# A change to a kernel

A Trainium2 kernel in raw Bass. Each change is traced through the code before it is run; then its result is given, and at the end why.

## The inputs

From the reference program:

~~~python
kernel_name = 'mk_cond_resid_d2_seqx_r8_1a7272'
~~~

The reference program's inputs, by name, type and shape:

~~~text
x: float32 [32, 32, 256]
cond_2048: float32 [32, 256]
L1_cond_ada_w: float32 [256, 1536]
L1_cond_ada_b: float32 [1536]
L1_cond_qkv_w: float32 [256, 6144]
L1_cond_qkv_b: float32 [6144]
L1_cond_out_w: float32 [2048, 256]
L1_cond_out_b: float32 [256]
L1_cond_ffn_w1: float32 [256, 1024]
L1_cond_ffn_b1: float32 [1024]
L1_cond_ffn_w2: float32 [1024, 256]
L1_cond_ffn_b2: float32 [256]
~~~

## The kernel

This version passes the check below. Parts that the changes do not touch are left out, as marked.

~~~python
from contextlib import ExitStack
import concourse.bass as bass
from concourse import mybir
F32 = mybir.dt.float32
F32R = mybir.dt.float32r
ALU = mybir.AluOpType
ACT = mybir.ActivationFunctionType
AX_X = mybir.AxisListType.X
P = 128
HALVES = 2
EPS = 1e-6
def cond_resid_block_kernel(nc, x, cond, ada_w, ada_b, qkv_w, qkv_b, out_w, out_b,
                            ffn_w1, ffn_b1, ffn_w2, ffn_b2, out):
    B, T, C = x.shape
    TOK = B * T
    CT = C // P
    INNER = out_w.shape[0]
    NH = INNER // P
    GH = 4
    NG = NH // GH
    HT = TOK // HALVES
    HB = B // HALVES
    TG = HT // P
    QB = P // T
    MLP = ffn_w1.shape[1]
    MT = MLP // P
    ADA = ada_w.shape[1] // P
    SCALE = float(P) ** -0.5
    PIECE = 512
    UNIT_BANKS = 2 * GH + TG
    assert T == 32 and HT == PIECE and GH * P == PIECE and CT == 2 and MT == 8
    B_QKV, B_ADA = 0, 3 * NH
    B_OUT = B_ADA + ADA
    B_F1 = B_OUT + CT
    B_F2 = B_F1 + MT
    NBIAS = B_F2 + CT
    SHIFT1, SCALE1, GATE1, SHIFT2, SCALE2, GATE2 = range(6)
    ADA1 = 2 * CT
    CHUNKS = [(0, HT // 2), (HT // 2, HT // 2), (HT, HT)]
    NC = len(CHUNKS)
    XCH = HT // 2
    NX = TOK // XCH
    XB_B = XCH // T
    SLOTS = C // QB
    CBLK = SLOTS // NX
    NORMS = CHUNKS + [(0, HT), (HT, HT)]
    with ExitStack() as ctx:
        def sb(name, shape, dt=F32):
            return ctx.enter_context(nc.sbuf_tensor(name, shape, dt))
        def sem(name):
            return ctx.enter_context(nc.semaphore(name))
# ... lines 52 to 56 left out
        raw = sb("raw", [P, 8 * PIECE])
        wh = sb("wh", [P, 8 * PIECE], F32R)
        wl = sb("wl", [P, 8 * PIECE], F32R)
        pool = sb("pool", [P, 16 * PIECE])
        with nc.sbuf_tensor("conv_out", [P, SLOTS, B], F32) as conv_out:
            pass
        pt = sb("pt", [P, HALVES, GH, TG, P])
        with nc.sbuf_tensor("adaw", [P, CT, ada_w.shape[1]], F32) as adaw:
# ... lines 65 to 68 left out
        pe_ = sb("pexp", [P, PIECE])
        pn = sb("pnorm", [P, PIECE])
        ident = sb("ident", [P, P])
        pick = sb("pick", [P, 2, CT, T])
        zrows = sb("zrows", [T - 1, C])
        ones = sb("ones", [P, P])
        rows = sb("rows", [NBIAS, P])
        crow = sb("crow", [B, C])
        bT = sb("bT", [P, NBIAS])
# ... lines 78 to 84 left out
        rs = sb("rs", [P, TG])
        mhalf = sb("mhalf", [P, TG])
        vt = sb("vt", [P, TG, T])
        with nc.sbuf_tensor("toep", [P, QB, T, SLOTS], F32) as toep:
            pass
        hh = sb("hh", [P, MT, HT], F32R)
        hl = sb("hl", [P, MT, HT], F32R)
        q_sb = pool[:, 0:2048].rearrange("p (h t) -> p h t", h=GH)
        k_sb = pool[:, 2048:4096].rearrange("p (h t) -> p h t", h=GH)
        v_sb = pool[:, 4096:8192].rearrange("p (s g n) -> p s g n", s=HALVES, g=TG)
        xtok = pool[:, 6144:8192].rearrange("p (n c) -> p n c", c=C)
        xq = pool[:, 0:2048].rearrange("p (s i n) -> p s i n", s=SLOTS, i=QB)
        hf = q_sb
        sq2 = k_sb
        otok = v_sb
        banks = [ctx.enter_context(nc.psum_tensor(f"bank{i}", [P, 512], F32)) for i in range(8)]
        PB, S_BANK, OB, YB = banks[0:3], banks[3], banks[4:6], banks[6:8]
        XB, CB = PB + YB[0:1], [S_BANK, OB[0], OB[1], YB[1]]
        cond_pad = nc.dram_tensor("cond_padded", [QB, 2 * T - 1, SLOTS], F32)
        def pad_rows(r0, r1):
            return bass.AP(cond_pad, r0 * SLOTS, [[SLOTS, r1 - r0], [(2 * T - 1) * SLOTS, QB], [1, SLOTS]])
        SPREAD_BY_ACT = [(i, g) for g in range(QB) for i in range(QB)][1::3]
        s_x = [sem(f"x_half{n}_loaded") for n in range(HALVES)]
        s_toep = sem("toeplitz_loaded")
        s_tz = (sem("toeplitz_zeroed_by_vector"), sem("toeplitz_zeroed_by_gpsimd"))
        s_xq = (sem("x_by_channel_by_scalar"), sem("x_by_channel_by_vector"))
        s_zr, s_pad = sem("zero_rows_set"), sem("cond_padded_written")
        s_row = [sem("cond_loaded"), sem("biases_loaded")]
        s_adaw = [sem("adaw_first_loaded"), sem("adaw_rest_loaded")]
        s_raw = [sem(f"raw_{n}_loaded") for n in ("q", "k", "v", "o")]
        s_const, s_id0, s_zero = sem("constants_set"), sem("ident_zeroed"), sem("pt_zeroed")
        s_condt, s_cond = sem("cond_transposed"), sem("cond_copied")
        s_bt, s_btc = sem("biases_transposed"), sem("biases_copied")
# ... lines 118 to 121 left out
        s_xc = (sem("xc_copied_by_scalar"), sem("xc_copied_by_vector"))
        s_adap, s_adat = sem("ada_product"), sem("ada_steps")
# ... lines 124 to 126 left out
        s_sc, s_mod, s_x1f = sem("ln_scaled"), sem("ln_normed"), sem("x1_full")
        s_hi, s_lo = sem("x1_high"), sem("x1_low")
        s_whi, s_wlo = sem("weights_high"), sem("weights_low")
        s_proj, s_ev = sem("projections"), sem("projections_copied")
        s_s, s_mx, s_sd, s_e = sem("scores"), sem("score_max"), sem("scores_less_max"), sem("exps")
        s_sum, s_rc, s_pn, s_pt = sem("exp_sums"), sem("sum_recips"), sem("probs"), sem("probs_transposed")
        s_pv, s_ohi, s_olo = sem("attn_out"), sem("attn_out_high"), sem("attn_out_low")
# ... lines 134 to 140 left out
        def part(t, ct, span):
            return t[:, ct, span[0]:span[0] + span[1]]
        def half(t, ct, n):
            return part(t, ct, (n * HT, HT))
        def by_batch(ap):
            return ap.rearrange("p (b t) -> p b t", t=T)
        def ada(chunk, ct, span):
            b0, nb = span[0] // T, span[1] // T
            return adaT[:, CT * chunk + ct, b0:b0 + nb].unsqueeze(2).to_broadcast([P, nb, T])
        def ln_in(n, ct):
            return part(xc if n < NC else yacc, ct, NORMS[n])
        def ln_c(n, ct):
            return part(yacc if n < NC else x0, ct, NORMS[n])
# ... lines 154 to 156 left out
            return half(x0, ct, 1) if n == NC else sq2[:, ct, :]
        STAT_BANK = [S_BANK, OB[0], OB[1], YB[0], OB[0]]
        RSTD_BANK = [S_BANK, OB[0], OB[1], S_BANK, OB[0]]
        ADA_PARTS = [(0, ADA1), (ADA1, ADA)]
        ADA_BANKS = [YB[1], YB[1]]
        ADA_STEPS = [1, 3]
        ALL, FRONT, BACK = slice(0, HT), slice(0, HT // 2), slice(HT // 2, HT)
        FFN2_PIECES = [(0, 0, YB[0][:, ALL], ALL), (0, 1, YB[1][:, ALL], ALL), (1, 0, YB[0][:, ALL], ALL),
                       (1, 1, YB[1][:, FRONT], FRONT), (1, 1, PB[0][:, FRONT], BACK)]
        out_v = out.rearrange("(n q) t c -> (q t) n c", q=QB)
        x_v = x.rearrange("(n q) t c -> (q t) n c", q=QB)
        qkv_v = qkv_w.rearrange("(k p) n -> p k n", p=P)
        block = ctx.enter_context(nc.Block())
        @block.sync
        def _(sp):
            def load_adaw(i, c0, c1):
                sp.dma_start(adaw[:, :, c0:c1], ada_w.rearrange("(k p) n -> p k n", p=P)[:, :, c0:c1])\
                    .then_inc(s_adaw[i], 16)
            def load_group(hg):
                for i in range(3):
                    if not isinstance(hg, int):
                        sp.wait_ge(s_wlo, hg * 8 - 8 + 2 * i + 2)
                    sp.dma_start(raw[:, 1024 * i:1024 * (i + 1)].rearrange("p (k n) -> p k n", k=CT),
                                 qkv_v[:, :, bass.ds(hg * PIECE + i * INNER, PIECE)]).then_inc(s_raw[i], 16)
                if not isinstance(hg, int):
                    sp.wait_ge(s_wlo, hg * 8)
                sp.dma_start(raw[:, 3072:4096].rearrange("p (h n) -> p h n", h=GH),
                             out_w[bass.ds(hg * PIECE, PIECE), :].rearrange("(h p) n -> p h n", p=P))\
                    .then_inc(s_raw[3], 16)
            for n in range(HALVES):
                sp.dma_start(xtok[:, 4 * n:4 * n + 4, :], x_v[:, 4 * n:4 * n + 4, :]).then_inc(s_x[n], 16)
            sp.wait_ge(s_pad, 32)
            for g in (0, 2, 1, 3):
                sp.wait_ge(s_tz[g // 2], g % 2 + 1)
                sp.dma_start(toep[T * g:T * (g + 1), g, :, :].rearrange("p u s -> p (u s)"),
                             bass.AP(cond_pad, g * (2 * T - 1) * SLOTS, [[SLOTS, T], [1, T * SLOTS]]))\
                    .then_inc(s_toep, 16)
            load_adaw(0, 0, ADA1 * P)
            load_adaw(1, ADA1 * P, ADA * P)
            load_group(0)
            with sp.Fori(1, NG) as hg:
                load_group(hg)
            w1_v = ffn_w1.rearrange("(k p) n -> p k n", p=P)
            w2_v = ffn_w2.rearrange("(k p) n -> p k n", p=P)
            for i in range(4):
                sp.wait_ge(s_wlo, 8 * (NG - 1) + 2 * i + 2)
                dst = raw[:, 1024 * i:1024 * (i + 1)]
                if i < 2:
                    sp.dma_start(dst, w1_v[:, i, :]).then_inc(s_raw[i], 16)
                else:
                    sp.dma_start(dst.rearrange("p (k n) -> p k n", k=4), w2_v[:, 4 * (i - 2):4 * (i - 1), :])\
                        .then_inc(s_raw[i], 16)
            for n in range(2 * HALVES):
                sp.wait_ge(s_fe[n % 2], n // 2 + 1)
                sp.dma_start(out_v[:, 2 * n:2 * n + 2, :],
                             otok[:, 0, n, :].rearrange("p (m c) -> p m c", c=C)).then_inc(s_out, 16)
            sp.wait_ge(s_out, 16 * 2 * HALVES)
        @block.gpsimd
        def _(g):
            g.memset(ident[:, :], 0.0).then_inc(s_id0, 1)
            g.wait_ge(s_id0, 1)
            g.affine_select(out=ident[:, :], in_=ident[:, :], compare_op=ALU.not_equal, fill=1.0,
                            base=0, pattern=[[-1, P]], channel_multiplier=1).then_inc(s_const, 1)
            g.memset(ones[:, :], 1.0 / C).then_inc(s_const, 1)
            g.memset(mhalf[:, :], -0.5).then_inc(s_const, 1)
            g.memset(pick[:, :, :, :], 0.0).then_inc(s_id0, 1)
            g.wait_ge(s_id0, 2)
            g.affine_select(out=pick[:, :, :, :], in_=pick[:, :, :, :], compare_op=ALU.not_equal, fill=1.0,
                            base=1 - T, pattern=[[-T, 2], [-2 * T, CT], [1, T]], channel_multiplier=1)\
                .then_inc(s_const, 1)
            for q in (2, 3):
                g.memset(toep[:, q, :, :], 0.0).then_inc(s_tz[1], 1)
            g.wait_ge(s_const, 4)
            def low_parts(hg, pieces):
                for p in pieces:
                    cols = slice(PIECE * p, PIECE * (p + 1))
                    g.wait_ge(s_whi, hg * 8 + (p + 1))
                    g.tensor_tensor(wl[:, cols], raw[:, cols], wh[:, cols].bitcast(F32), ALU.subtract)\
                        .then_inc(s_wlo, 1)
            def rstd(n):
                nt = NORMS[n][1] // P
                g.wait_ge(s_ve, n + 1)
                g.tensor_tensor(rs[:, 0:nt], ve[:, 0:nt], mhalf[:, 0:nt], ALU.pow).then_inc(s_rs, 1)
            rstd(0)
            low_parts(0, range(0, 4))
            rstd(1)
            low_parts(0, range(4, 6))
            g.wait_ge(s_sel, NX)
            g.memset(pt[:, :, :, :, :], 0.0).then_inc(s_zero, 1)
            rstd(2)
            low_parts(0, range(6, 8))
            low_parts(1, range(0, 6))
            with g.Fori(1, NG - 1) as hg:
                low_parts(hg, range(6, 8))
                low_parts(hg + 1, range(0, 6))
            low_parts(NG - 1, range(6, 8))
            low_parts(NG, range(0, 4))
            rstd(3)
            low_parts(NG, range(4, 8))
            def hidden_low(n, m):
                g.wait_ge(s_hhi, MT * n + m + 1)
                g.tensor_tensor(hl[:, m, :], hf[:, m % 4, :], hh[:, m, :].bitcast(F32), ALU.subtract)\
                    .then_inc(s_hlo[0], 1)
            for m in (0, 2, 4):
                hidden_low(0, m)
            rstd(4)
            hidden_low(0, 6)
            for m in (0, 2, 4, 6):
                hidden_low(1, m)
        @block.scalar
        def _(a):
            a.dma_start(crow[:, :], cond).then_inc(s_row[0], 16)
            a.dma_start(pad_rows(0, T), cond.rearrange("k (g s) -> k g s", g=QB)).then_inc(s_pad, 16)
            a.wait_ge(s_zr, 1)
            a.dma_start(pad_rows(T, 2 * T - 1), zrows[:, :].rearrange("k (g s) -> k g s", g=QB)).then_inc(s_pad, 16)
            for at, src in ((B_QKV, qkv_b), (B_ADA, ada_b), (B_OUT, out_b), (B_F1, ffn_b1), (B_F2, ffn_b2)):
                n = src.shape[0] // P
                a.dma_start(rows[at:at + n, :], src.rearrange("(n p) -> n p", p=P)).then_inc(s_row[1], 16)
            def high_parts(hg, pieces):
                first = isinstance(hg, int) and hg == 0
                for p in pieces:
                    cols = slice(PIECE * p, PIECE * (p + 1))
                    if p % 2 == 0:
                        a.wait_ge(s_raw[p // 2], hg * 16 + 16)
                        if not first:
                            if p < 6:
                                a.wait_ge(s_proj, hg * 24 - 8 + 4 * (p // 2))
                            else:
                                a.wait_ge(s_y, hg * 4)
                    a.activation(wh[:, cols], raw[:, cols], ACT.Copy).then_inc(s_whi, 1)
            a.wait_ge(s_const, 3)
            a.activation(rs[:, :], mhalf[:, :], ACT.Copy)
            def conv_copy(k):
                a.wait_ge(s_cv, k + 1)
                a.activation(conv_out[:, CBLK * k:CBLK * (k + 1), :],
                             CB[k][:, :].rearrange("p (s b) -> p s b", b=B), ACT.Copy).then_inc(s_co[0], 1)
            def xc_copy(n):
                a.wait_ge(s_sel, n + 1)
                a.activation(xc[:, :, XCH * n:XCH * (n + 1)],
                             XB[n][:, :].rearrange("p (k t) -> p k t", k=CT), ACT.Copy).then_inc(s_xc[0], 1)
            def group_biases(hg, first, count):
                if not (isinstance(hg, int) and hg == 0):
                    if first == 0:
                        a.wait_ge(s_ev, hg * 24)
                    else:
                        a.wait_ge(s_ohi, hg * 8)
                    a.sem_inc(s_bgfree, 1)
                if isinstance(hg, int) and hg == 0:
                    a.wait_ge(s_btc, 1)
                src = bT[:, B_QKV:B_QKV + 3 * NH].rearrange("p (w g h) -> p w g h", w=3, g=NG)
                a.activation(bg[:, first:first + count, :], src[:, first:first + count, bass.ds(hg, 1), :]
                             .rearrange("p w g h -> p w (g h)"), ACT.Copy).then_inc(s_bg, 1)
            def squares(n):
                for ct in range(CT):
                    a.wait_ge(s_xm, CT * n + ct + 1)
                    a.activation(ln_sq(n, ct), ln_c(n, ct), ACT.Square).then_inc(s_sq, 1)
            def x1_high(n):
                for ct in range(CT):
                    a.wait_ge(s_x1f, CT * n + ct + 1)
                    a.activation(part(x1h, ct, NORMS[n]), ln_c(n, ct), ACT.Copy).then_inc(s_hi, 1)
            for n in range(HALVES):
                a.wait_ge(s_x[n], 16)
            for i, g in SPREAD_BY_ACT:
                a.activation(xq[T * g:T * (g + 1), :, i, :],
                             xtok[T * i:T * (i + 1), :, SLOTS * g:SLOTS * (g + 1)].rearrange("p n s -> p s n"),
                             ACT.Copy).then_inc(s_xq[0], 1)
            a.wait_ge(s_bt, 1)
            a.activation(bT[:, :], CB[2][:, 0:NBIAS], ACT.Copy).then_inc(s_btc, 1)
            conv_copy(0)
            conv_copy(2)
            xc_copy(0)
            squares(0)
            xc_copy(2)
            group_biases(0, 0, 3)
            high_parts(0, range(0, 2))
            squares(1)
            high_parts(0, range(2, 4))
            x1_high(0)
            high_parts(0, range(4, 6))
            def evac(hg, u, j):
                a.wait_ge(s_proj, hg * 24 + (12 * u + j + 1))
                src = PB[j % 3][:, :]
                if j < 2 * GH:
                    dst = (q_sb if j < GH else k_sb)[:, j % GH, :]
                    a.activation(dst, src, ACT.Identity, bias=bg[:, j // GH, j % GH:j % GH + 1])\
                        .then_inc(s_ev, 1)
                else:
                    a.activation(v_sb[:, u, j - 2 * GH, :], src, ACT.Copy).then_inc(s_ev, 1)
# ... lines 345 to 357 left out
            def exps(hg, u):
                a.wait_ge(s_sd, hg * 2 + (u + 1))
                a.activation(pe_[:, :], sd[:, :], ACT.Exp, scale=SCALE).then_inc(s_e, 1)
# ... lines 361 to 441 left out
            for n in range(HALVES):
                a.wait_ge(s_ft, 2 * n + 2)
                a.activation(otok[:, 0, 2 * n + 1, :], OB[1][:, :], ACT.Copy).then_inc(s_fe[1], 1)
        @block.vector
        def _(v):
            v.memset(zrows[:, :], 0.0).then_inc(s_zr, 1)
            for q in (0, 1):
                v.memset(toep[:, q, :, :], 0.0).then_inc(s_tz[0], 1)
            v.wait_ge(s_condt, 1)
            v.tensor_copy(condT[:, :, :], CB[3][:, 0:CT * B].rearrange("p (k b) -> p k b", k=CT))\
                .then_inc(s_cond, 1)
            def conv_copy(k):
                v.wait_ge(s_cv, k + 1)
                v.tensor_copy(conv_out[:, CBLK * k:CBLK * (k + 1), :],
                              CB[k][:, :].rearrange("p (s b) -> p s b", b=B)).then_inc(s_co[1], 1)
            def xc_copy(n):
                v.wait_ge(s_sel, n + 1)
                v.tensor_copy(xc[:, :, XCH * n:XCH * (n + 1)],
                              XB[n][:, :].rearrange("p (k t) -> p k t", k=CT)).then_inc(s_xc[1], 1)
            def xc_ready(n):
                if n != 1:
# ... lines 463 to 465 left out
            def centre(n):
                v.wait_ge(s_mean, n + 1)
                if n < NC:
                    xc_ready(n)
                else:
                    v.wait_ge(s_in, CT * (n - NC + 1))
                for ct in range(CT):
                    v.tensor_tensor(ln_c(n, ct), ln_in(n, ct), STAT_BANK[n][:, 0:NORMS[n][1]], ALU.subtract)\
                        .then_inc(s_xm, 1)
            def scale_up(n):
                for ct in range(CT):
                    v.wait_ge(s_sq, CT * n + ct + 1)
                    c = by_batch(ln_c(n, ct))
                    v.tensor_tensor(c, c, ada(SCALE1 if n < NC else SCALE2, ct, NORMS[n]), ALU.mult)\
                        .then_inc(s_sc, 1)
            def var_eps(n):
                v.wait_ge(s_var, n + 1)
                if n < 2:
                    nt = NORMS[n][1] // P
                    v.tensor_scalar(ve[:, 0:nt], STAT_BANK[n][:, 0:nt], EPS, None, ALU.add).then_inc(s_ve, 1)
                else:
                    v.transpose(vt[:, :, :], STAT_BANK[n][:, 0:P].rearrange("p (k r) -> p k r", r=T))\
                        .then_inc(s_vt, 1)
                    v.wait_ge(s_vt, n - 1)
                    v.tensor_scalar(ve[:, :], vt[:, :, 0:1].rearrange("p k r -> p (k r)"), EPS, None, ALU.add)\
                        .then_inc(s_ve, 1)
            def norm(n):
                v.wait_ge(s_rb, n + 1)
                v.wait_ge(s_sc, CT * (n + 1))
                for ct in range(CT):
                    v.tensor_tensor(ln_c(n, ct), ln_c(n, ct), RSTD_BANK[n][:, 0:NORMS[n][1]], ALU.mult)\
                        .then_inc(s_mod, 1)
            def shift(n):
                for ct in range(CT):
                    v.wait_ge(s_mod, CT * n + ct + 1)
                    c = by_batch(ln_c(n, ct))
                    v.tensor_tensor(c, c, ada(SHIFT1 if n < NC else SHIFT2, ct, NORMS[n]), ALU.add)\
                        .then_inc(s_x1f, 1)
            def x1_low(n):
                for ct in range(CT):
                    v.wait_ge(s_hi, CT * n + ct + 1)
                    v.tensor_tensor(part(x1l, ct, NORMS[n]), ln_c(n, ct),
                                    part(x1h, ct, NORMS[n]).bitcast(F32), ALU.subtract).then_inc(s_lo, 1)
            def modulation(i):
                (m0, m1), n = ADA_PARTS[i], ADA_PARTS[i][1] - ADA_PARTS[i][0]
                v.wait_ge(s_adap, i + 1)
                v.tensor_tensor(adaT[:, m0:m1, :], ADA_BANKS[i][:, 0:n * B].rearrange("p (m b) -> p m b", b=B),
                                bT[:, B_ADA + m0:B_ADA + m1].unsqueeze(2).to_broadcast([P, n, B]),
                                ALU.add).then_inc(s_adat, 1)
            def one_plus(i, scale):
                v.wait_ge(s_adat, ADA_STEPS[i])
                sc = adaT[:, CT * scale:CT * (scale + 1), :]
                v.tensor_scalar(sc, sc, 1.0, None, ALU.add).then_inc(s_adat, 1)
                v.wait_ge(s_adat, ADA_STEPS[i] + 1)
            def softmax_front(hg, u):
                scores = S_BANK[:, :].rearrange("p (n k) -> p n k", k=T)
                v.wait_ge(s_s, hg * 2 + (u + 1))
                v.tensor_reduce(mx[:, :], scores, AX_X, ALU.max).then_inc(s_mx, 1)
                v.wait_ge(s_mx, hg * 2 + (u + 1))
                v.tensor_tensor(sd[:, :].rearrange("p (n k) -> p n k", k=T), scores,
                                mx[:, :].unsqueeze(2).to_broadcast([P, GH * TG, T]), ALU.subtract)\
                    .then_inc(s_sd, 1)
# ... lines 528 to 544 left out
            def softmax_back(hg, u):
                softmax_probs(hg, u)
                softmax_transpose(hg, u)
# ... lines 548 to 555 left out
            def add_y(hg, prev, first=False):
                hn = prev % 2
                for ct in range(CT):
                    v.wait_ge(s_y, hg * 4 + (2 * prev + ct + 1))
                    if first:
                        v.tensor_copy(half(yacc, ct, hn), YB[ct][:, :]).then_inc(s_ya, 1)
                    else:
                        v.wait_ge(s_ya, hg * 4 + (2 * prev + ct - 3))
                        v.tensor_tensor(half(yacc, ct, hn), half(yacc, ct, hn), YB[ct][:, :], ALU.add)\
                            .then_inc(s_ya, 1)
            def unit(hg, u, first_y=False):
                o_low(hg, u - 1, range(GH))
                add_y(hg, u - 1, first_y)
                softmax_front(hg, u)
                softmax_back(hg, u)
            for n in range(HALVES):
                v.wait_ge(s_x[n], 16)
            for g in range(QB):
                for i in range(QB):
                    if (i, g) not in SPREAD_BY_ACT:
                        v.tensor_copy(xq[T * g:T * (g + 1), :, i, :],
                                      xtok[T * i:T * (i + 1), :, SLOTS * g:SLOTS * (g + 1)]
                                      .rearrange("p n s -> p s n")).then_inc(s_xq[1], 1)
            conv_copy(1)
            conv_copy(3)
            xc_copy(1)
            centre(0)
            v.wait_ge(s_btc, 1)
            modulation(0)
            one_plus(0, SCALE1)
            scale_up(0)
            var_eps(0)
            centre(1)
            norm(0)
            shift(0)
            x1_low(0)
            scale_up(1)
            var_eps(1)
            xc_copy(3)
            norm(1)
            shift(1)
            x1_low(1)
            centre(2)
            modulation(1)
            one_plus(1, SCALE2)
            scale_up(2)
            var_eps(2)
            norm(2)
# ... lines 604 to 651 left out
            def hidden_low(n, m):
                v.wait_ge(s_hhi, MT * n + m + 1)
                v.tensor_tensor(hl[:, m, :], hf[:, m % 4, :], hh[:, m, :].bitcast(F32), ALU.subtract)\
                    .then_inc(s_hlo[1], 1)
# ... lines 656 to 679 left out
            def store_copy(n):
                v.wait_ge(s_ft, 2 * n + 1)
                v.tensor_copy(otok[:, 0, 2 * n, :], S_BANK[:, :]).then_inc(s_fe[0], 1)
# ... lines 683 to 692 left out
        def _(pe):
            pe.wait_ge(s_const, 1)
            pe.wait_ge(s_row[0], 16)
            for ct in range(CT):
                m = pe.transpose(CB[3][:, B * ct:B * (ct + 1)], crow[:, ct * P:(ct + 1) * P], ident[0:B, 0:B])
            m.then_inc(s_condt, 1)
            for n in range(NX):
                pe.wait_ge(s_x[n // 2], 16)
                for i in range(2 * CT):
                    ct, t = divmod(i, 2)
                    pe.matmul(XB[n][:, P * i:P * (i + 1)], xtok[:, 2 * n + t, ct * P:(ct + 1) * P], ident[:, :],
                              start=(i == 0), stop=False, is_transpose=True, skip_group_check=True)
            pe.wait_ge(s_row[1], 16 * 5)
            pe.transpose(CB[2][:, 0:NBIAS], rows[:, :], ident[0:NBIAS, 0:NBIAS]).then_inc(s_bt, 1)
            def conv(k):
                if k == 2:
                    pe.wait_ge(s_btc, 1)
                if k == 3:
                    pe.wait_ge(s_cond, 1)
                for s in range(CBLK):
                    c = CBLK * k + s
                    for j in range(QB):
                        m = pe.matmul(CB[k][T * j:T * (j + 1), B * s:B * (s + 1)], toep[:, j, :, c],
                                      xq[:, c, :, :].rearrange("p i n -> p n i"), start=True, stop=True)
                m.then_inc(s_cv, 1)
            def turn(n):
                if n == 0:
                    pe.wait_ge(s_co[0], 2)
                    pe.wait_ge(s_co[1], 2)
                    pe.wait_ge(s_const, 4)
                tiles = XB[n][:, :].rearrange("p (k b t) -> p k b t", k=CT, b=XB_B)
                for b in range(XB_B):
                    for q in range(QB):
                        s0 = T * (q % 2)
                        m = pe.matmul(tiles[T * q:T * (q + 1), :, b, :], conv_out[:, s0:s0 + T, XB_B * n + b],
                                      pick[:, q // 2, :, :], start=False, stop=(b == XB_B - 1), skip_group_check=True)
                m.then_inc(s_sel, 1)
            pe.wait_ge(s_toep, 16 * QB)
            pe.wait_ge(s_xq[0], len(SPREAD_BY_ACT))
            pe.wait_ge(s_xq[1], QB * QB - len(SPREAD_BY_ACT))
            for k in range(NX):
                conv(k)
            def mean(n):
                if n >= NC:
                    pe.wait_ge(s_in, CT * (n - NC + 1))
                if n in (0, 2):
                    pe.wait_ge(s_xc[0], n // 2 + 1)
                if n in (1, 2):
                    pe.wait_ge(s_xc[1], n)
                for ct in range(CT):
                    m = pe.matmul(STAT_BANK[n][:, 0:NORMS[n][1]], ones[:, :], ln_in(n, ct),
                                  start=(ct == 0), stop=(ct == CT - 1))
                m.then_inc(s_mean, 1)
            def var(n):
                pe.wait_ge(s_sq, CT * (n + 1))
                if n < 2:
                    for t in range(NORMS[n][1] // P):
                        for ct in range(CT):
                            m = pe.matmul(STAT_BANK[n][:, t:t + 1], ln_sq(n, ct)[:, t * P:(t + 1) * P],
                                          ones[:, 0:1], start=(ct == 0), stop=(ct == CT - 1))
                else:
                    for ct in range(CT):
                        for t in range(TG):
                            m = pe.matmul(STAT_BANK[n][T * t:T * (t + 1), 0:P], ones[:, 0:T],
                                          ln_sq(n, ct)[:, t * P:(t + 1) * P], start=(ct == 0), stop=(ct == CT - 1))
                m.then_inc(s_var, 1)
            def spread(n):
                pe.wait_ge(s_rs, n + 1)
                for k in range(NORMS[n][1] // P):
                    if n < 2:
                        dst = RSTD_BANK[n][:, k * P:(k + 1) * P]
                    else:
                        dst = RSTD_BANK[n][:, :].rearrange("p (t k r) -> p k t r", t=TG, r=T)[:, k]
                    m = pe.matmul(dst, rs[:, k:k + 1].to_broadcast([P, P]), ident[:, :], start=True, stop=True)
                m.then_inc(s_rb, 1)
            def modulation(i):
                m0, m1 = ADA_PARTS[i]
                for c in range(m0, m1):
                    for kt in range(CT):
                        m = pe.matmul(ADA_BANKS[i][:, (c - m0) * B:(c - m0 + 1) * B],
                                      adaw[:, kt, c * P:(c + 1) * P], condT[:, kt, :],
                                      start=(kt == 0), stop=(kt == CT - 1))
                m.then_inc(s_adap, 1)
            turn(0)
            turn(1)
            mean(0)
            pe.wait_ge(s_adaw[0], 16)
            modulation(0)
            var(0)
            turn(2)
            mean(1)
            spread(0)
            turn(3)
            var(1)
            pe.wait_ge(s_adaw[1], 16)
            pe.wait_ge(s_adat, ADA_STEPS[0])
            modulation(1)
            def three(dst, w_cols, act, start, stop):
                a_hi, a_lo = act
                pe.matmul(dst, wl[:, w_cols], a_hi, start=start, stop=False)
                pe.matmul(dst, wh[:, w_cols], a_lo, start=False, stop=False)
                return pe.matmul(dst, wh[:, w_cols], a_hi, start=False, stop=stop)
# ... lines 795 to 817 left out
            def project_chunk(chunk, banks_of):
                t0, nt = CHUNKS[chunk]
                toks = slice(t0, t0 + nt)
                for i in banks_of:
                    j = 6 * chunk + i
                    if i % 2 == 0:
                        pe.wait_ge(s_wlo, i + 2)
                    if j >= 3:
                        pe.wait_ge(s_ev, j - 2)
                    if i < 4:
                        for h in range(2):
                            for kt in range(CT):
                                c0 = 1024 * (i // 2) + PIECE * kt + P * (2 * (i % 2) + h)
                                m = three(PB[j % 3][:, nt * h:nt * (h + 1)], slice(c0, c0 + P),
                                          (x1h[:, kt, toks], x1l[:, kt, toks]), kt == 0, kt == CT - 1)
                    else:
                        m = v_tile(PB[j % 3][:, :], t0 + P * (i - 4))
                    m.then_inc(s_proj, 1)
            def scores(hg, u):
                pe.wait_ge(s_ev, hg * 24 + (12 * u + (2 * GH if not (isinstance(hg, int) and hg + u == 0) else 10)))
                if not (isinstance(hg, int) and hg + u == 0):
                    pe.wait_ge(s_sd, hg * 2 + u)
                for h in range(GH):
                    for t in range(TG):
                        for b in range(QB):
                            c = t * P + b * T
                            m = pe.matmul(S_BANK[b * T:(b + 1) * T, (h * TG + t) * T:(h * TG + t + 1) * T],
                                          q_sb[:, h, c:c + T], k_sb[:, h, c:c + T], start=True, stop=True)
                m.then_inc(s_s, 1)
# ... lines 847 to 868 left out
            def unit(hg, u, first=False, last=False):
                project(hg, u, range(0, 4))
                attend(hg, u - 1, 0, first)
                attend(hg, u - 1, 1, first)
                project(hg, u, (4,))
                attend(hg, u - 1, 2, first)
                out_proj(hg, u - 1, 0, first)
                attend(hg, u - 1, 3, first)
                for h in (1, 2, 3):
                    out_proj(hg, u - 1, h, first)
                project(hg, u, (5, 6, 7, 8))
                scores(hg, u)
                if last:
                    mean(3)
                project(hg, u, (9, 10, 11))
                if last:
                    var(3)
            pe.wait_ge(s_lo, CT)
            pe.wait_ge(s_adat, 2)
            project_chunk(0, (0, 1))
            spread(1)
            project_chunk(0, (2, 3))
            mean(2)
            project_chunk(0, (4, 5))
            pe.wait_ge(s_lo, CT * 2)
# ... lines 894 to 898 left out
            scores(0, 0)
            project_chunk(1, (5,))
            pe.wait_ge(s_lo, CT * 3)
            pe.wait_ge(s_adat, ADA_STEPS[1])
            unit(0, 1, first=True)
            with pe.Fori(1, NG - 1) as hg:
                unit(hg, 0)
# ... lines 906 to 971 left out
_INS = ['x', 'cond_2048', 'L1_cond_ada_w', 'L1_cond_ada_b', 'L1_cond_qkv_w', 'L1_cond_qkv_b', 'L1_cond_out_w',
        'L1_cond_out_b', 'L1_cond_ffn_w1', 'L1_cond_ffn_b1', 'L1_cond_ffn_w2', 'L1_cond_ffn_b2']
_OUTS = [((32, 32, 256), 'float32')]
def kernel(**inputs):
# ... lines 976 to 981 left out
    for name in _INS:
        a = _np.ascontiguousarray(inputs[name])
        arrays[f"in_{name}_dram"] = a
        args.append(nc.dram_tensor(f"in_{name}_dram", a.shape, _mybir.dt.from_np(a.dtype), kind="ExternalInput").ap())
    for i, (shape, dtype) in enumerate(_OUTS):
        dt = _mybir.dt.from_np(_np.dtype(dtype))
        args.append(nc.dram_tensor(f"out_{i}_dram", shape, dt, kind="ExternalOutput").ap())
# ... lines 989 to 993 left out
~~~

## The check

Each version is built for the chip and then run in the instruction-level simulator with its race detector on. The run must end, and the outputs must be finite and agree with the reference within bounds. A version can fail by a data race, a semaphore race, a deadlock, NaN or inf, wrong values, a read of memory that it has not written, or a refusal by the build. The simulator fills memory that was never written with NaN and refuses most reads of bytes that still belong to an earlier tile.

## Change 1, to the kernel above

~~~diff
--- before.py
+++ after.py
@@ -58,7 +58,7 @@
         wh = sb("wh", [P, 8 * PIECE], F32R)
         wl = sb("wl", [P, 8 * PIECE], F32R)
         pool = sb("pool", [P, 16 * PIECE])
-        with nc.sbuf_tensor("conv_out", [P, SLOTS, B], F32) as conv_out:
+        with nc.sbuf_tensor("conv_out", [P, B, SLOTS], F32) as conv_out:
             pass
         pt = sb("pt", [P, HALVES, GH, TG, P])
         with nc.sbuf_tensor("adaw", [P, CT, ada_w.shape[1]], F32) as adaw:
@@ -69,7 +69,7 @@
         pe_ = sb("pexp", [P, PIECE])
         pn = sb("pnorm", [P, PIECE])
         ident = sb("ident", [P, P])
-        pick = sb("pick", [P, 2, CT, T])
+        pick = sb("pick", [P, CT, 2, T])
         zrows = sb("zrows", [T - 1, C])
         ones = sb("ones", [P, P])
         rows = sb("rows", [NBIAS, P])
@@ -85,15 +85,15 @@
         rs = sb("rs", [P, TG])
         mhalf = sb("mhalf", [P, TG])
         vt = sb("vt", [P, TG, T])
-        with nc.sbuf_tensor("toep", [P, QB, T, SLOTS], F32) as toep:
+        with nc.sbuf_tensor("toep", [P, SLOTS, QB, T], F32) as toep:
             pass
         hh = sb("hh", [P, MT, HT], F32R)
         hl = sb("hl", [P, MT, HT], F32R)
         q_sb = pool[:, 0:2048].rearrange("p (h t) -> p h t", h=GH)
         k_sb = pool[:, 2048:4096].rearrange("p (h t) -> p h t", h=GH)
         v_sb = pool[:, 4096:8192].rearrange("p (s g n) -> p s g n", s=HALVES, g=TG)
-        xtok = pool[:, 6144:8192].rearrange("p (n c) -> p n c", c=C)
-        xq = pool[:, 0:2048].rearrange("p (s i n) -> p s i n", s=SLOTS, i=QB)
+        xq = pool[:, 0:2048].rearrange("p (b s) -> p b s", b=B)
+        toep_in = pool[:, 2048:4096].rearrange("p (u s) -> p u s", u=T)
         hf = q_sb
         sq2 = k_sb
         otok = v_sb
@@ -103,11 +103,12 @@
         cond_pad = nc.dram_tensor("cond_padded", [QB, 2 * T - 1, SLOTS], F32)
         def pad_rows(r0, r1):
             return bass.AP(cond_pad, r0 * SLOTS, [[SLOTS, r1 - r0], [(2 * T - 1) * SLOTS, QB], [1, SLOTS]])
-        SPREAD_BY_ACT = [(i, g) for g in range(QB) for i in range(QB)][1::3]
-        s_x = [sem(f"x_half{n}_loaded") for n in range(HALVES)]
+        BLOCKS_DVE, BLOCKS_ACT, BLOCKS_POOL = (0, 1), (2,), (3,)
+        s_x = sem("x_loaded")
         s_toep = sem("toeplitz_loaded")
+        s_tp = [sem(f"toeplitz_slots{k}_placed") for k in range(NX)]
         s_tz = (sem("toeplitz_zeroed_by_vector"), sem("toeplitz_zeroed_by_gpsimd"))
-        s_xq = (sem("x_by_channel_by_scalar"), sem("x_by_channel_by_vector"))
+        s_xi = sem("x_in_conv_banks")
         s_zr, s_pad = sem("zero_rows_set"), sem("cond_padded_written")
         s_row = [sem("cond_loaded"), sem("biases_loaded")]
         s_adaw = [sem("adaw_first_loaded"), sem("adaw_rest_loaded")]
@@ -127,6 +128,7 @@
         s_sc, s_mod, s_x1f = sem("ln_scaled"), sem("ln_normed"), sem("x1_full")
         s_hi, s_lo = sem("x1_high"), sem("x1_low")
         s_whi, s_wlo = sem("weights_high"), sem("weights_low")
+        s_vlow = sem("first_v_weights_low")
         s_proj, s_ev = sem("projections"), sem("projections_copied")
         s_s, s_mx, s_sd, s_e = sem("scores"), sem("score_max"), sem("scores_less_max"), sem("exps")
         s_sum, s_rc, s_pn, s_pt = sem("exp_sums"), sem("sum_recips"), sem("probs"), sem("probs_transposed")
@@ -157,14 +159,14 @@
             return half(x0, ct, 1) if n == NC else sq2[:, ct, :]
         STAT_BANK = [S_BANK, OB[0], OB[1], YB[0], OB[0]]
         RSTD_BANK = [S_BANK, OB[0], OB[1], S_BANK, OB[0]]
-        ADA_PARTS = [(0, ADA1), (ADA1, ADA)]
-        ADA_BANKS = [YB[1], YB[1]]
-        ADA_STEPS = [1, 3]
+        ADA_PARTS = [(CT, 2 * CT), (0, CT), (ADA1, 2 * ADA1), (2 * ADA1, ADA)]
+        ADA_BANKS = [YB[0], YB[0], OB[1], YB[1]]
+        ADA_STEPS = [1, 3, 4, 5]
         ALL, FRONT, BACK = slice(0, HT), slice(0, HT // 2), slice(HT // 2, HT)
         FFN2_PIECES = [(0, 0, YB[0][:, ALL], ALL), (0, 1, YB[1][:, ALL], ALL), (1, 0, YB[0][:, ALL], ALL),
                        (1, 1, YB[1][:, FRONT], FRONT), (1, 1, PB[0][:, FRONT], BACK)]
         out_v = out.rearrange("(n q) t c -> (q t) n c", q=QB)
-        x_v = x.rearrange("(n q) t c -> (q t) n c", q=QB)
+        x_v = x.rearrange("b t c -> t b c")
         qkv_v = qkv_w.rearrange("(k p) n -> p k n", p=P)
         block = ctx.enter_context(nc.Block())
         @block.sync
@@ -183,17 +185,20 @@
                 sp.dma_start(raw[:, 3072:4096].rearrange("p (h n) -> p h n", h=GH),
                              out_w[bass.ds(hg * PIECE, PIECE), :].rearrange("(h p) n -> p h n", p=P))\
                     .then_inc(s_raw[3], 16)
-            for n in range(HALVES):
-                sp.dma_start(xtok[:, 4 * n:4 * n + 4, :], x_v[:, 4 * n:4 * n + 4, :]).then_inc(s_x[n], 16)
+            sp.dma_start(pad_rows(0, T), cond.rearrange("k (g s) -> k g s", g=QB)).then_inc(s_pad, 16)
+            for g in (0, 1):
+                sp.dma_start(xq[T * g:T * (g + 1), :, :], x_v[:, :, SLOTS * g:SLOTS * (g + 1)]).then_inc(s_x, 16)
             sp.wait_ge(s_pad, 32)
-            for g in (0, 2, 1, 3):
-                sp.wait_ge(s_tz[g // 2], g % 2 + 1)
-                sp.dma_start(toep[T * g:T * (g + 1), g, :, :].rearrange("p u s -> p (u s)"),
+            for g in range(QB):
+                sp.dma_start(toep_in[T * g:T * (g + 1), :, :].rearrange("p u s -> p (u s)"),
                              bass.AP(cond_pad, g * (2 * T - 1) * SLOTS, [[SLOTS, T], [1, T * SLOTS]]))\
                     .then_inc(s_toep, 16)
             load_adaw(0, 0, ADA1 * P)
+            for at, src in ((B_QKV, qkv_b), (B_ADA, ada_b), (B_OUT, out_b), (B_F1, ffn_b1), (B_F2, ffn_b2)):
+                n = src.shape[0] // P
+                sp.dma_start(rows[at:at + n, :], src.rearrange("(n p) -> n p", p=P)).then_inc(s_row[1], 16)
+            load_group(0)
             load_adaw(1, ADA1 * P, ADA * P)
-            load_group(0)
             with sp.Fori(1, NG) as hg:
                 load_group(hg)
             w1_v = ffn_w1.rearrange("(k p) n -> p k n", p=P)
@@ -222,11 +227,19 @@
             g.memset(pick[:, :, :, :], 0.0).then_inc(s_id0, 1)
             g.wait_ge(s_id0, 2)
             g.affine_select(out=pick[:, :, :, :], in_=pick[:, :, :, :], compare_op=ALU.not_equal, fill=1.0,
-                            base=1 - T, pattern=[[-T, 2], [-2 * T, CT], [1, T]], channel_multiplier=1)\
+                            base=1 - T, pattern=[[-2 * T, CT], [-T, 2], [1, T]], channel_multiplier=1)\
                 .then_inc(s_const, 1)
-            for q in (2, 3):
-                g.memset(toep[:, q, :, :], 0.0).then_inc(s_tz[1], 1)
+            for k in (2, 3):
+                g.memset(toep[:, CBLK * k:CBLK * (k + 1), :, :], 0.0).then_inc(s_tz[1], 1)
             g.wait_ge(s_const, 4)
+            g.wait_ge(s_toep, 16 * QB)
+            g.wait_ge(s_tz[0], 2)
+            g.wait_ge(s_tz[1], 2)
+            for k in range(NX):
+                for q in BLOCKS_POOL:
+                    rows_q, slots = slice(T * q, T * (q + 1)), slice(CBLK * k, CBLK * (k + 1))
+                    g.tensor_copy(toep[rows_q, slots, q, :].rearrange("p s u -> p u s"), toep_in[rows_q, :, slots])\
+                        .then_inc(s_tp[k], 1)
             def low_parts(hg, pieces):
                 for p in pieces:
                     cols = slice(PIECE * p, PIECE * (p + 1))
@@ -237,10 +250,12 @@
                 nt = NORMS[n][1] // P
                 g.wait_ge(s_ve, n + 1)
                 g.tensor_tensor(rs[:, 0:nt], ve[:, 0:nt], mhalf[:, 0:nt], ALU.pow).then_inc(s_rs, 1)
+            g.wait_ge(s_tp[NX - 1], QB)
+            low_parts(0, range(0, 4))
             rstd(0)
-            low_parts(0, range(0, 4))
+            g.wait_ge(s_vlow, 2)
+            g.sem_inc(s_wlo, 2)
             rstd(1)
-            low_parts(0, range(4, 6))
             g.wait_ge(s_sel, NX)
             g.memset(pt[:, :, :, :, :], 0.0).then_inc(s_zero, 1)
             rstd(2)
@@ -265,13 +280,11 @@
                 hidden_low(1, m)
         @block.scalar
         def _(a):
-            a.dma_start(crow[:, :], cond).then_inc(s_row[0], 16)
-            a.dma_start(pad_rows(0, T), cond.rearrange("k (g s) -> k g s", g=QB)).then_inc(s_pad, 16)
             a.wait_ge(s_zr, 1)
             a.dma_start(pad_rows(T, 2 * T - 1), zrows[:, :].rearrange("k (g s) -> k g s", g=QB)).then_inc(s_pad, 16)
-            for at, src in ((B_QKV, qkv_b), (B_ADA, ada_b), (B_OUT, out_b), (B_F1, ffn_b1), (B_F2, ffn_b2)):
-                n = src.shape[0] // P
-                a.dma_start(rows[at:at + n, :], src.rearrange("(n p) -> n p", p=P)).then_inc(s_row[1], 16)
+            for g in (2, 3):
+                a.dma_start(xq[T * g:T * (g + 1), :, :], x_v[:, :, SLOTS * g:SLOTS * (g + 1)]).then_inc(s_x, 16)
+            a.dma_start(crow[:, :], cond).then_inc(s_row[0], 16)
             def high_parts(hg, pieces):
                 first = isinstance(hg, int) and hg == 0
                 for p in pieces:
@@ -288,7 +301,7 @@
             a.activation(rs[:, :], mhalf[:, :], ACT.Copy)
             def conv_copy(k):
                 a.wait_ge(s_cv, k + 1)
-                a.activation(conv_out[:, CBLK * k:CBLK * (k + 1), :],
+                a.activation(conv_out[:, :, CBLK * k:CBLK * (k + 1)].rearrange("p b s -> p s b"),
                              CB[k][:, :].rearrange("p (s b) -> p s b", b=B), ACT.Copy).then_inc(s_co[0], 1)
             def xc_copy(n):
                 a.wait_ge(s_sel, n + 1)
@@ -314,25 +327,26 @@
                 for ct in range(CT):
                     a.wait_ge(s_x1f, CT * n + ct + 1)
                     a.activation(part(x1h, ct, NORMS[n]), ln_c(n, ct), ACT.Copy).then_inc(s_hi, 1)
-            for n in range(HALVES):
-                a.wait_ge(s_x[n], 16)
-            for i, g in SPREAD_BY_ACT:
-                a.activation(xq[T * g:T * (g + 1), :, i, :],
-                             xtok[T * i:T * (i + 1), :, SLOTS * g:SLOTS * (g + 1)].rearrange("p n s -> p s n"),
-                             ACT.Copy).then_inc(s_xq[0], 1)
+            a.wait_ge(s_toep, 16 * QB)
+            a.wait_ge(s_tz[0], 2)
+            a.wait_ge(s_tz[1], 2)
+            for k in range(NX):
+                for g in BLOCKS_ACT:
+                    rows_g, slots = slice(T * g, T * (g + 1)), slice(CBLK * k, CBLK * (k + 1))
+                    a.activation(toep[rows_g, slots, g, :].rearrange("p s u -> p u s"), toep_in[rows_g, :, slots],
+                                 ACT.Copy).then_inc(s_tp[k], 1)
+            conv_copy(0)
             a.wait_ge(s_bt, 1)
-            a.activation(bT[:, :], CB[2][:, 0:NBIAS], ACT.Copy).then_inc(s_btc, 1)
-            conv_copy(0)
+            a.activation(bT[:, :], XB[0][:, 0:NBIAS], ACT.Copy).then_inc(s_btc, 1)
+            high_parts(0, range(0, 2))
             conv_copy(2)
+            high_parts(0, range(2, 6))
+            group_biases(0, 0, 3)
             xc_copy(0)
             squares(0)
+            squares(1)
+            x1_high(0)
             xc_copy(2)
-            group_biases(0, 0, 3)
-            high_parts(0, range(0, 2))
-            squares(1)
-            high_parts(0, range(2, 4))
-            x1_high(0)
-            high_parts(0, range(4, 6))
             def evac(hg, u, j):
                 a.wait_ge(s_proj, hg * 24 + (12 * u + j + 1))
                 src = PB[j % 3][:, :]
@@ -445,14 +459,14 @@
         @block.vector
         def _(v):
             v.memset(zrows[:, :], 0.0).then_inc(s_zr, 1)
-            for q in (0, 1):
-                v.memset(toep[:, q, :, :], 0.0).then_inc(s_tz[0], 1)
+            for k in (0, 1):
+                v.memset(toep[:, CBLK * k:CBLK * (k + 1), :, :], 0.0).then_inc(s_tz[0], 1)
             v.wait_ge(s_condt, 1)
             v.tensor_copy(condT[:, :, :], CB[3][:, 0:CT * B].rearrange("p (k b) -> p k b", k=CT))\
                 .then_inc(s_cond, 1)
             def conv_copy(k):
                 v.wait_ge(s_cv, k + 1)
-                v.tensor_copy(conv_out[:, CBLK * k:CBLK * (k + 1), :],
+                v.tensor_copy(conv_out[:, :, CBLK * k:CBLK * (k + 1)].rearrange("p b s -> p s b"),
                               CB[k][:, :].rearrange("p (s b) -> p s b", b=B)).then_inc(s_co[1], 1)
             def xc_copy(n):
                 v.wait_ge(s_sel, n + 1)
@@ -568,21 +582,26 @@
                 add_y(hg, u - 1, first_y)
                 softmax_front(hg, u)
                 softmax_back(hg, u)
-            for n in range(HALVES):
-                v.wait_ge(s_x[n], 16)
-            for g in range(QB):
-                for i in range(QB):
-                    if (i, g) not in SPREAD_BY_ACT:
-                        v.tensor_copy(xq[T * g:T * (g + 1), :, i, :],
-                                      xtok[T * i:T * (i + 1), :, SLOTS * g:SLOTS * (g + 1)]
-                                      .rearrange("p n s -> p s n")).then_inc(s_xq[1], 1)
+            v.wait_ge(s_toep, 16 * QB)
+            v.wait_ge(s_tz[0], 2)
+            v.wait_ge(s_tz[1], 2)
+            for k in range(NX):
+                for g in BLOCKS_DVE:
+                    rows_g, slots = slice(T * g, T * (g + 1)), slice(CBLK * k, CBLK * (k + 1))
+                    v.tensor_copy(toep[rows_g, slots, g, :].rearrange("p s u -> p u s"), toep_in[rows_g, :, slots])\
+                        .then_inc(s_tp[k], 1)
             conv_copy(1)
             conv_copy(3)
-            xc_copy(1)
-            centre(0)
             v.wait_ge(s_btc, 1)
             modulation(0)
             one_plus(0, SCALE1)
+            for p in (4, 5):
+                cols = slice(PIECE * p, PIECE * (p + 1))
+                v.wait_ge(s_whi, p + 1)
+                v.tensor_tensor(wl[:, cols], raw[:, cols], wh[:, cols].bitcast(F32), ALU.subtract).then_inc(s_vlow, 1)
+            centre(0)
+            xc_copy(1)
+            modulation(1)
             scale_up(0)
             var_eps(0)
             centre(1)
@@ -591,13 +610,14 @@
             x1_low(0)
             scale_up(1)
             var_eps(1)
-            xc_copy(3)
             norm(1)
             shift(1)
             x1_low(1)
+            xc_copy(3)
+            modulation(2)
+            modulation(3)
+            one_plus(3, SCALE2)
             centre(2)
-            modulation(1)
-            one_plus(1, SCALE2)
             scale_up(2)
             var_eps(2)
             norm(2)
@@ -696,42 +716,34 @@
             for ct in range(CT):
                 m = pe.transpose(CB[3][:, B * ct:B * (ct + 1)], crow[:, ct * P:(ct + 1) * P], ident[0:B, 0:B])
             m.then_inc(s_condt, 1)
-            for n in range(NX):
-                pe.wait_ge(s_x[n // 2], 16)
-                for i in range(2 * CT):
-                    ct, t = divmod(i, 2)
-                    pe.matmul(XB[n][:, P * i:P * (i + 1)], xtok[:, 2 * n + t, ct * P:(ct + 1) * P], ident[:, :],
-                              start=(i == 0), stop=False, is_transpose=True, skip_group_check=True)
-            pe.wait_ge(s_row[1], 16 * 5)
-            pe.transpose(CB[2][:, 0:NBIAS], rows[:, :], ident[0:NBIAS, 0:NBIAS]).then_inc(s_bt, 1)
+            pe.wait_ge(s_const, 4)
+            pe.wait_ge(s_x, 16 * QB)
+            for k in range(NX):
+                if k == NX - 1:
+                    pe.wait_ge(s_cond, 1)
+                pe.matmul(CB[k][:, :], pick[:, :, :, :].rearrange("p k a u -> p (k a u)"),
+                          xq[:, :, CBLK * k:CBLK * (k + 1)].rearrange("p b s -> p s b"),
+                          start=True, stop=False, skip_group_check=True)
             def conv(k):
-                if k == 2:
-                    pe.wait_ge(s_btc, 1)
-                if k == 3:
-                    pe.wait_ge(s_cond, 1)
+                pe.wait_ge(s_tp[k], QB)
                 for s in range(CBLK):
                     c = CBLK * k + s
-                    for j in range(QB):
-                        m = pe.matmul(CB[k][T * j:T * (j + 1), B * s:B * (s + 1)], toep[:, j, :, c],
-                                      xq[:, c, :, :].rearrange("p i n -> p n i"), start=True, stop=True)
+                    m = pe.matmul(CB[k][:, B * s:B * (s + 1)], toep[:, c, :, :].rearrange("p j u -> p (j u)"),
+                                  xq[:, :, c], start=False, stop=(s == CBLK - 1), skip_group_check=True)
                 m.then_inc(s_cv, 1)
             def turn(n):
                 if n == 0:
                     pe.wait_ge(s_co[0], 2)
                     pe.wait_ge(s_co[1], 2)
-                    pe.wait_ge(s_const, 4)
+                if n == 3:
+                    pe.wait_ge(s_adat, ADA_STEPS[1])
                 tiles = XB[n][:, :].rearrange("p (k b t) -> p k b t", k=CT, b=XB_B)
                 for b in range(XB_B):
                     for q in range(QB):
                         s0 = T * (q % 2)
-                        m = pe.matmul(tiles[T * q:T * (q + 1), :, b, :], conv_out[:, s0:s0 + T, XB_B * n + b],
-                                      pick[:, q // 2, :, :], start=False, stop=(b == XB_B - 1), skip_group_check=True)
+                        m = pe.matmul(tiles[T * q:T * (q + 1), :, b, :], conv_out[:, XB_B * n + b, s0:s0 + T],
+                                      pick[:, :, q // 2, :], start=True, stop=True)
                 m.then_inc(s_sel, 1)
-            pe.wait_ge(s_toep, 16 * QB)
-            pe.wait_ge(s_xq[0], len(SPREAD_BY_ACT))
-            pe.wait_ge(s_xq[1], QB * QB - len(SPREAD_BY_ACT))
-            for k in range(NX):
-                conv(k)
             def mean(n):
                 if n >= NC:
                     pe.wait_ge(s_in, CT * (n - NC + 1))
@@ -773,20 +785,25 @@
                                       adaw[:, kt, c * P:(c + 1) * P], condT[:, kt, :],
                                       start=(kt == 0), stop=(kt == CT - 1))
                 m.then_inc(s_adap, 1)
-            turn(0)
-            turn(1)
-            mean(0)
+            conv(0)
+            conv(1)
+            pe.wait_ge(s_row[1], 16 * 5)
+            pe.transpose(XB[0][:, 0:NBIAS], rows[:, :], ident[0:NBIAS, 0:NBIAS]).then_inc(s_bt, 1)
+            conv(2)
+            conv(3)
             pe.wait_ge(s_adaw[0], 16)
             modulation(0)
+            pe.wait_ge(s_btc, 1)
+            turn(0)
+            mean(0)
+            turn(1)
+            pe.wait_ge(s_adat, ADA_STEPS[0])
+            modulation(1)
             var(0)
-            turn(2)
             mean(1)
             spread(0)
-            turn(3)
+            turn(2)
             var(1)
-            pe.wait_ge(s_adaw[1], 16)
-            pe.wait_ge(s_adat, ADA_STEPS[0])
-            modulation(1)
             def three(dst, w_cols, act, start, stop):
                 a_hi, a_lo = act
                 pe.matmul(dst, wl[:, w_cols], a_hi, start=start, stop=False)
@@ -887,7 +904,14 @@
             pe.wait_ge(s_adat, 2)
             project_chunk(0, (0, 1))
             spread(1)
-            project_chunk(0, (2, 3))
+            pe.wait_ge(s_xc[0], 2)
+            project_chunk(0, (2,))
+            turn(3)
+            pe.wait_ge(s_adaw[1], 16)
+            modulation(2)
+            project_chunk(0, (3,))
+            modulation(3)
+            pe.wait_ge(s_adat, ADA_STEPS[2])
             mean(2)
             project_chunk(0, (4, 5))
             pe.wait_ge(s_lo, CT * 2)
@@ -899,7 +923,7 @@
             scores(0, 0)
             project_chunk(1, (5,))
             pe.wait_ge(s_lo, CT * 3)
-            pe.wait_ge(s_adat, ADA_STEPS[1])
+            pe.wait_ge(s_adat, ADA_STEPS[3])
             unit(0, 1, first=True)
             with pe.Fori(1, NG - 1) as hg:
                 unit(hg, 0)
~~~

### Trace

1. Hunks in order.
 - `conv_out`, `pick` and `toep` get new dimension orders.
 - `xq` becomes `pool[:, 0:2048]` as `[b, s]`, and `toep_in` is `pool[:, 2048:4096]`. `xtok` goes.
 - Semaphores: one `s_x`, four `s_tp`, plus `s_xi` (no use shown) and `s_vlow`. `s_xq` goes.
 - `ADA_PARTS` becomes four parts on banks 6, 6, 5, 7, with steps 1, 3, 4, 5.
 - SP: loads are reordered, and the Toeplitz DMA lands in `toep_in`.
 - Pool: zeroes slots, copies block 3, and does low parts 0-3. It then adds 2 to `s_wlo` by `g.sem_inc`.
 - ACT: block 2 copies, biases from bank 0, new order.
 - DVE: blocks 0 and 1, low parts 4 and 5, four modulations, `xc_copy(3)` later.
 - PE: x opens the conv banks by a `pick` matmul, one conv matmul per slot, fresh groups in `turn`, `turn(3)` and modulations 2 and 3 among the projections.

2. Is the new arithmetic the same? With T=32, QB=4, SLOTS=64, CBLK=16, `pick` is 1 where `p = 32(2k+a) + 31-u`. Opening `CB[k]` puts x reversed in time in row `32j+u`. `toep[32g+tau, s, g, u]` is `cond_pad[g, tau+u, s]`, so the conv rows are reversed too. `turn` reverses once more. For q=3, k=1 the channel is 64*3+32+s = 128+96+s. Rhs order `(s b)` has 16*32 = 512 columns, one bank. The values agree.

3. Who writes the operands first? `toep` is zeroed by DVE (slots 0-31) and Pool (32-63). Every copier waits `s_toep` 64, `s_tz[0]` 2 and `s_tz[1]` 2. Per k, DVE adds 2, ACT 1 and Pool 1, which makes QB=4 before `conv(k)`. `xq` comes from four DMAs with a wait for the full 64. `pick` has `s_const` 4. `toep_in` holds 32*64 = 2048 words, exactly its range. Its reads end before `conv(3)`, so before any projection is evacuated over it. Closed.

4. PSUM groups. The opener uses `start=True` over all 512 columns, setting the bits. The conv matmuls with `start=False` then add, as the Trainium skill's PSUM page describes. Bank 7 first held the cond transpose, and `s_cond` 1 precedes its opener. `turn` starts anew for each b and quadrant on disjoint columns; clearing bits keeps data, and nothing accumulates afterwards. Legal.

5. Bank reuse.
 - Bank 0 holds the biases, and `s_btc` 1 precedes `turn(0)`.
 - Bank 6: modulation 0, then modulation 1 after `s_adat` 1, then `turn(3)` after 3.
 - Bank 5: modulation 2, then `mean(2)` after 4.
 - Bank 7: modulation 3; `unit(0, 1)` waits for 5.
 - Bank 2: `s_xc[0]` 2 precedes `project_chunk(0, (2,))`.
 - Banks 3-5 and 7 were emptied by the conv copies that `turn(0)` awaits.
 No collision remains.

6. `adaT`: part 0 is SCALE1, part 1 SHIFT1, part 2 GATE1 and SHIFT2, part 3 SCALE2 and GATE2. `s_adat` on DVE runs 1, 2, 3, 4, 5, 6. Does `shift(0)` read SHIFT1 before modulation 1 lands? `norm(0)` waits `s_rb` 1, which rests on `spread(0)`, `rstd(0)` and `var_eps(0)`. That last instruction follows modulation 1 in the strict-FIFO DVE queue, so the chain covers it.

7. Deadlock, printed part.
 - DVE does conv copies 1 and 3 and modulation 0, then waits `s_whi` 5 and 6. ACT gives these after `conv_copy(2)`.
 - PE goes `turn(0)`, `mean(0)` (needs `s_xc[0]` 1), `turn(1)`, modulation 1, `var(0)`, `mean(1)` (needs `s_xc[1]` 1).
 - `spread(0)` needs `rstd(0)`, whose earlier Pool work needs only `s_whi` 4.
 - `turn(3)` raises `s_sel` to 4, and Pool's wait for it stands after `rstd(1)`, which `spread(1)` needs earlier. No cycle.
 `xc_copy(3)` now follows `x1_low(1)`, which needs `x1_high(1)` on ACT. That call is in lines left out and is not judged.

8. `s_wlo`. Before, every increment came from completion of a Pool subtraction. Now:
 - `low_parts(0, range(0, 4))` gives four +1 on completion
 - `rstd(0)`
 - `g.wait_ge(s_vlow, 2)` then `g.sem_inc(s_wlo, 2)`
 Does the +2 certainly come after the four +1? `s_vlow` is DVE's, and depends only on `s_whi` 5 and 6. `rstd(0)` waits `s_ve` 1, from DVE through `s_var` and PE. Neither depends on a Pool low part having completed. The Trainium skill's PSUM page says sequencer instructions wait only for earlier engine instructions to be dispatched, and that an increment there is no completion signal. The four subtractions and the pow can therefore be queued or running when the +2 fires.

9. Who could be misled? PE's first `s_wlo` wait comes after `s_lo` 2, which rests on `s_rs` 1 and so on completion of `rstd(0)`. Earlier whole-instruction Pool semaphores precede it on PE's side, so PE looks protected. SP has no such path. In `Fori` trip hg=1 it waits for 8-8+0+2 = 2, then 4, then 6, with nothing else ordering it after Pool. The value 2 can come from parts 0 and 1, or from the `sem_inc` alone. The value 4 can come from parts 0-3, or from parts 0 and 1 plus the +2. After the wait SP writes `raw[:, 0:1024]`, which part 0 or 1 may still be reading. No line has Pool wait `s_wlo` 4 before the `sem_inc`.

10. Does the older `sem_inc` show a different contract? `group_biases` first waits `s_ev`, ACT's own completion count, and only then runs `a.sem_inc(s_bgfree, 1)`. That names completion explicitly. The new Pool increment lacks the matching wait. In typical timing the four subtractions end long before `s_ve` 1, so the numbers would come out right, and only an ordering analysis would object.

11. Weighing. Values, banks, first writes and the printed wait chains hold. The remaining fault is the sequencer increment of `s_wlo`, unordered with Pool's own completion increments, while SP waits for 2 and 4. It is possible on some schedules rather than certain, and whether the detector credits Pool program order to a `sem_inc` is open. The hidden ACT order is a lesser risk. The forecast is a semaphore race, at moderate confidence.

Verdict before the run: it fails with a semaphore race (chance of passing: 49 in 100).

### Result

The version failed with a semaphore race.

~~~text
SemaphoreRace: Pool (I-163) increments semaphore 151:weights_low from 4 to 6 and is not ordered after SP (I-3293)'s wait for it >= 2, which can be met by Pool (I-153) (incremented it to 1), Pool (I-155) (incremented it to 2) and also by this update: on hardware the wait may pass after either.
~~~

## Trying a fix

Step 8 found this. I-163 is `g.sem_inc(s_wlo, 2)`, raising `weights_low` from 4 to 6. I-153 and I-155 are the first two subtractions. I-3293 is SP's wait for 2, step 9's first `Fori` wait. The increment must follow all four completions, so Pool has to wait for `s_wlo` 4 first.

~~~diff
--- before.py
+++ after.py
@@ -255,4 +255,5 @@
             rstd(0)
             g.wait_ge(s_vlow, 2)
+            g.wait_ge(s_wlo, 4)
             g.sem_inc(s_wlo, 2)
             rstd(1)
~~~

With the wait, the +2 is ordered after every increment that SP's or PE's waits for 2 and 4 count, and the wait for 6 needs the +2 itself. The total stays 8 per group. Pool waits only for its own four subtractions, issued earlier, so no cycle arises. The remaining risk is a second fault hidden behind the first, most likely in the left-out ACT order or in memory shared with left-out tensors. Chance of passing: 80 in 100.

The patched version passed the check.

The pass confirms that Pool's wait for its own four increments closes the race, and that no second fault lay behind it in this check; the patched version was not run on a chip. The patch cures the fault. It gives up only Pool's freedom to credit parts 4 and 5 while its subtractions run, and keeps DVE's share of them. The printed lines show no other place to mend.

## Why change 1 failed

The deciding rule is the message's: an increment that can meet a wait in place of the increments that the wait counts, and is ordered neither after the wait nor after those increments, makes a semaphore race. The Trainium skill's PSUM page adds that a sequencer increment waits for dispatch, not completion, so a chip could overwrite live weights if Pool lagged (not run). Before the change `low_parts(0, range(4, 6))` counted parts 4 and 5 by completion of Pool's own instructions.

The trace in hindsight. The forecast was right. Steps 8 and 9 decided it.

A false statement in step 7: "whose earlier Pool work needs only `s_whi` 4". Pool also waits `s_toep` 64, both `s_tz` at 2 and `g.wait_ge(s_tp[NX - 1], QB)`, that is 4. These come from DMA, DVE, ACT and Pool work that waits for no statistics, so no cycle follows. Step 8 is also wrong that `s_vlow` "depends only on `s_whi` 5 and 6": DVE's two subtractions stand behind its conv copies, its wait for `s_btc`, modulation 0 and `one_plus(0, SCALE1)`. None of these waits for a Pool low part, so the conclusion of step 8 holds.

The result settles step 11's doubt: the checker does not take Pool program order as ordering the `sem_inc` after its subtractions. The patched version's pass settles the left-out `x1_high(1)` order in the simulator. Step 9's "PE looks protected" stayed a guess, and the message names only SP.

To carry over. When part of a semaphore's count is credited by a bare `sem_inc`, list the lower-valued waits that it could meet, and check for each that the `sem_inc` is ordered after that wait or after the increments that the wait counts. A wait on the issuing queue for those completion increments, as in the patch, gives the second order.
